# A change to a kernel

A Trainium2 kernel in Tile for eight cores. Each change is traced through the code before it is run; then its result is given, and at the end why.

## The reference

~~~python
import numpy as np
import jax
import jax.numpy as jnp
def _softmax(x, axis=-1):
    return jax.nn.softmax(x, axis=axis)
def _gelu(x):
    return jax.nn.gelu(x, approximate=True)
def _silu(x):
    return jax.nn.silu(x)
def _sigmoid(x):
    return jax.nn.sigmoid(x)
def _layernorm(x, axis=-1, eps=1e-05):
    m = jnp.mean(x, axis=axis, keepdims=True)
    v = jnp.var(x, axis=axis, keepdims=True)
    return (x - m) / jnp.sqrt(v + eps)
def _scatter_add(tgt, idx, src, axis=0):
    return tgt.at[idx].add(src)
def _segment_sum(src, seg, n):
    return jax.ops.segment_sum(src, seg, n)
kernel_name = 'mk_adaln_ffn_d1_seqx_r8_eb8bde'
def setup_float32(seed: int=0):
    np.random.seed(seed)
    _w = jnp.asarray
    def _rec_inputs():
        import jax
        import jax.numpy as jnp
        _rk = jax.random.key(0)
        x = -1.394e-06 + 0.9999 * jax.random.normal(jax.random.fold_in(_rk, 1), (128, 32, 256), jnp.float32)
        _lenS = 32 - jax.random.randint(jax.random.fold_in(_rk, 7), (128,), 0, max(1, 32 // 4) + 1, jnp.int32)
        _lenS2 = 32 - jax.random.randint(jax.random.fold_in(_rk, 8), (128,), 0, max(1, 32 // 4) + 1, jnp.int32)
        cond_2048 = -0.00499425 + 1.0058 * jax.random.normal(jax.random.fold_in(_rk, 11), (128, 256), jnp.float32)
        return (x, cond_2048)
    x, cond_2048 = _rec_inputs()
    def _L0_cond_setup():
        import jax, jax.numpy as jnp
        import numpy as np
        B, T, D = (16, 128, 256)
        key = jax.random.key(0)
        k0, k1, k2, k3 = jax.random.split(key, 4)
        scale = 1.0 / np.sqrt(D)
        return {'initial_state': jax.random.normal(k0, (B, D), jnp.float32), 'inputs': jax.random.normal(k1, (B, T, D), jnp.float32), 'W_ih': jax.random.normal(k2, (D, 3 * D), jnp.float32) * scale, 'W_hh': jax.random.normal(k3, (D, 3 * D), jnp.float32) * scale, 'b_ih': jnp.zeros((3 * D,), jnp.float32), 'b_hh': jnp.zeros((3 * D,), jnp.float32)}
    _L0_cond_all = _L0_cond_setup()
    _L0_cond_in = {k: v for k, v in _L0_cond_all.items() if k in ('W_ih', 'W_hh', 'b_ih', 'b_hh')}
    del _L0_cond_all
    def _L0_ffn_setup():
        import jax, jax.numpy as jnp
        import numpy as np
        GROUP_SIZE = 64
        def ternary_quant(w_fp32, g=GROUP_SIZE):
            w = w_fp32.astype(jnp.bfloat16)
            w_g = w.reshape(-1, g)
            scale = jnp.clip(jnp.mean(jnp.abs(w_g), axis=-1, keepdims=True), 1e-08, None)
            q = jnp.clip(jnp.round(w_g / scale), -1, 1)
            w_hat = (q * scale).reshape(w.shape)
            return w + jax.lax.stop_gradient(w_hat - w)
        def rms_norm(x):
            eps = jnp.finfo(x.dtype).eps.astype(jnp.float32)
            xf = x.astype(jnp.float32)
            inv = jax.lax.rsqrt(jnp.mean(xf * xf, axis=-1, keepdims=True) + eps)
            return (xf * inv).astype(x.dtype)
        key = jax.random.key(0)
        k1, k2, k3 = jax.random.split(key, 3)
        B, S, D = (2, 256, 256)
        H = 4 * D
        x = jax.random.normal(k1, (B, S, D), dtype=jnp.float32).astype(jnp.bfloat16)
        w_gate_up = jax.random.normal(k2, (2 * H, D), dtype=jnp.float32) * 0.02
        w_proj = jax.random.normal(k3, (D, H), dtype=jnp.float32) * 0.02
        return {'x': x, 'w_gate_up': w_gate_up, 'w_proj': w_proj}
    _L0_ffn_all = _L0_ffn_setup()
    _L0_ffn_in = {k: v for k, v in _L0_ffn_all.items() if k in ('w_gate_up', 'w_proj')}
    del _L0_ffn_all
    return {'x': x, 'cond_2048': cond_2048, 'L0_cond_W_ih': _L0_cond_in['W_ih'], 'L0_cond_W_hh': _L0_cond_in['W_hh'], 'L0_cond_b_ih': _L0_cond_in['b_ih'], 'L0_cond_b_hh': _L0_cond_in['b_hh'], 'L0_ffn_w_gate_up': _L0_ffn_in['w_gate_up'], 'L0_ffn_w_proj': _L0_ffn_in['w_proj']}
def reference_float32(x, cond_2048, L0_cond_W_ih, L0_cond_W_hh, L0_cond_b_ih, L0_cond_b_hh, L0_ffn_w_gate_up, L0_ffn_w_proj):
    import jax
    import jax.numpy as jnp
    def _L0_cond_ref(initial_state, inputs, W_ih, W_hh, b_ih, b_hh):
        import jax, jax.numpy as jnp
        import numpy as np
        B, T, D = (16, 128, 256)
        def cell(h, x):
            gi = x @ W_ih + b_ih
            gh = h @ W_hh + b_hh
            i_r, i_z, i_n = jnp.split(gi, 3, axis=-1)
            h_r, h_z, h_n = jnp.split(gh, 3, axis=-1)
            r = jax.nn.sigmoid(i_r + h_r)
            z = jax.nn.sigmoid(i_z + h_z)
            n = jnp.tanh(i_n + r * h_n)
            h_new = (1.0 - z) * n + z * h
            return (h_new, h_new)
        xs = jnp.swapaxes(inputs, 0, 1)
        _, hs = jax.lax.scan(cell, initial_state, xs)
        return jnp.swapaxes(hs, 0, 1)
    def _L0_ffn_ref(x, w_gate_up, w_proj):
        import jax, jax.numpy as jnp
        import numpy as np
        GROUP_SIZE = 64
        def ternary_quant(w_fp32, g=GROUP_SIZE):
            w = w_fp32.astype(jnp.bfloat16)
            w_g = w.reshape(-1, g)
            scale = jnp.clip(jnp.mean(jnp.abs(w_g), axis=-1, keepdims=True), 1e-08, None)
            q = jnp.clip(jnp.round(w_g / scale), -1, 1)
            w_hat = (q * scale).reshape(w.shape)
            return w + jax.lax.stop_gradient(w_hat - w)
        def rms_norm(x):
            eps = jnp.finfo(x.dtype).eps.astype(jnp.float32)
            xf = x.astype(jnp.float32)
            inv = jax.lax.rsqrt(jnp.mean(xf * xf, axis=-1, keepdims=True) + eps)
            return (xf * inv).astype(x.dtype)
        wq_gu = ternary_quant(w_gate_up)
        gu = jnp.einsum('bsd,hd->bsh', x, wq_gu)
        gate, up = jnp.split(gu, 2, axis=-1)
        h = jax.nn.silu(gate) * up
        hn = rms_norm(h)
        wq_p = ternary_quant(w_proj)
        return jnp.einsum('bsh,dh->bsd', hn, wq_p)
    x = x + _L0_ffn_ref(_L0_cond_ref(cond_2048, x, L0_cond_W_ih, L0_cond_W_hh, L0_cond_b_ih, L0_cond_b_hh), L0_ffn_w_gate_up, L0_ffn_w_proj)
    return x
_drawn_inputs = setup_float32
def setup_float32(seed=0):
    import zlib
    import numpy as np
    out = dict(_drawn_inputs(seed))
    spreads = {'L0_cond_b_ih': (0.0, 0.1), 'L0_cond_b_hh': (0.0, 0.1)}
    factors = {}
    for name, (base, spread) in spreads.items():
        noise = np.random.default_rng([zlib.crc32(name.encode()), seed]).standard_normal(out[name].shape)
        drawn = base * np.exp(spread * noise) if base else spread * noise
        out[name] = jnp.asarray(drawn.astype(out[name].dtype))
    for name, factor in factors.items():
        out[name] = (out[name] * factor).astype(out[name].dtype)
    return out
def setup_inputs():
    return {k: jnp.asarray(v).astype(jnp.bfloat16) for k, v in setup_float32(0).items()}
def reference(**inputs):
    out = reference_float32(**{k: v.astype(jnp.float32) for k, v in inputs.items()})
    return jax.tree.map(lambda v: v.astype(jnp.bfloat16), out)
~~~

## The kernel

This version passes the check below. Lines that stand in the diff are not repeated here, as marked.

~~~python
import concourse.bass as bass
import concourse.tile as tile
from concourse import mybir
F32 = mybir.dt.float32
BF = mybir.dt.bfloat16
ACTF = mybir.ActivationFunctionType
ALU = mybir.AluOpType
ET = mybir.EngineType
B, T, D, H = 16, 32, 256, 1024
EPS = 1.1920928955078125e-07
CORES = ("core_a", "core_b", "hbm")
def input_shard_spec():
    return {
        "x": (CORES, None, None),
        "cond_2048": (CORES, None),
        "L0_ffn_w_gate_up": (CORES, None),
        "L0_ffn_w_proj": (None, CORES),
    }
def kernel(tc, ins, outs):
    nc = tc.nc
    x, cond = ins["x"], ins["cond_2048"]
    w_ih, w_hh = ins["L0_cond_W_ih"], ins["L0_cond_W_hh"]
    b_ih, b_hh = ins["L0_cond_b_ih"], ins["L0_cond_b_hh"]
    w_gu, w_pj = ins["L0_ffn_w_gate_up"], ins["L0_ffn_w_proj"]
    out = outs[0]
    group = [list(range(8))]
    with (
        tc.sbuf_pool(name="const", bufs=1) as cp,
        tc.sbuf_pool(name="work", bufs=4) as wp,
        tc.psum_pool(name="ring", bufs=1) as rp,
        tc.psum_pool(name="psum", bufs=3) as pp,
    ):
        ident = cp.tile([128, 128], BF, name="ident")
        xt = [cp.tile([128, 256], BF, name=f"xt{c}") for c in range(4)]
        wih = cp.tile([128, 2, 768], BF, name="wih")
        whh_rz = cp.tile([128, 2, 512], BF, name="whh_rz")
        whh_n = cp.tile([128, 2, 256], BF, name="whh_n")
        whv = cp.tile([128, 2, 2, 256], BF, name="whv")
        ct = cp.tile([B, 256], BF, name="ct")
        bias = cp.tile([128, 128], BF, name="bias")
        wn = cp.tile([128, 12, 64], BF, name="wn")
        x2 = cp.tile([128, 2, T * B], BF, name="x2")
        x4 = cp.tile([128, 2, T * B], BF, name="x4")
        hT = cp.tile([128, 2, T * B], BF, name="hT")
        h0 = cp.tile([128, 2, B], BF, name="h0")
        H0 = cp.tile([128, 2, B], BF, name="H0")
        ws_gu = cp.tile([128, 512], BF, name="ws_gu")
        ws_pj = cp.tile([128, 256], BF, name="ws_pj")
        ev_gu = cp.tile([128, 8, 512], BF, name="ev_gu")
        ev_pj = cp.tile([128, 8, 256], BF, name="ev_pj")
        eye2 = cp.tile([128, 12], BF, name="eye2")
        selRZ = cp.tile([128, 2, 2, B], BF, name="selRZ")
        selN = cp.tile([128, 2, B, 2], BF, name="selN")
# ... lines 54 to 65 stand in the diff
        Zb = rp.tile([128, 16, 2, B], F32, name="Zb")
        spare = rp.tile([128, 512], F32, name="spare")
        Nb = [rp.tile([128, 8, 2, B, 2], F32, name=f"Nb{i}") for i in range(2)]
        nc.vector.memset(busy[:], 0.0)
        nc.vector.memset(bias[:], 0.0)
        def xsrc(t0, n):
            return x[:, t0 : t0 + n, :].rearrange("b t d -> t b d")
        def wsrc(w, lo, hi):
            return w[:, lo:hi].rearrange("(k p) n -> p k n", p=128)
        nc.sync.dma_start(out=wih[:], in_=wsrc(w_ih, 0, 768))
        nc.scalar.dma_start(out=ct[:], in_=cond[:, :])
        nc.gpsimd.dma_start(out=bias[6:12, :], in_=b_hh[:].rearrange("(m p) -> m p", p=128))
        nc.sync.dma_start(out=xt[0][:], in_=xsrc(0, 8))
        nc.scalar.dma_start(out=bias[0:6, :], in_=b_ih[:].rearrange("(m p) -> m p", p=128))
        nc.sync.dma_start(out=whh_rz[:], in_=wsrc(w_hh, 0, 512))
        nc.scalar.dma_start(out=whh_n[:], in_=wsrc(w_hh, 512, 768))
        nc.sync.dma_start(
            out=wn[:, 0:8, :].rearrange("p (a g) e -> p a (g e)", a=2),
            in_=w_gu[:, :].rearrange("(a p) d -> p a d", p=128),
        )
        nc.sync.dma_start(
            out=wn[:, 8:12, :].rearrange("p (a g) e -> p a (g e)", a=2),
            in_=w_pj[:, :].rearrange("(a p) h -> p a h", p=128),
        )
        for c in range(1, 4):
            nc.sync.dma_start(out=xt[c][:], in_=xsrc(8 * c, 8))
        for i, (t0, n) in enumerate(groups):
            if n == 8:
                xtail[i] = xt[t0 // 8]
            else:
                xtail[i] = cp.tile([n * B, 256], BF, name=f"xtail{i}")
                nc.sync.dma_start(out=xtail[i][:], in_=xsrc(t0, n))
        nc.vector.memset(warm[:], 0.0)
        nc.vector.memset(ident[:], 0.0)
        nc.vector.memset(eye2[:], 0.0)
        nc.scalar.activation(out=warm[:], in_=warm[:], func=ACTF.Silu)
        nc.gpsimd.affine_select(
            out=ident[:], in_=ident[:], compare_op=ALU.not_equal, fill=1.0,
            base=0, pattern=[[-1, 128]], channel_multiplier=1,
        )
        nc.gpsimd.affine_select(
# ... lines 107 to 113 stand in the diff
        def rows(lo, n):
            return eye2[:, lo : lo + n].unsqueeze(2).to_broadcast([128, n, B])
        nc.vector.tensor_tensor(out=selRZ[:].rearrange("p g m b -> p (g m) b"), in0=rows(0, 4), in1=rows(6, 4), op=ALU.add)
        nc.vector.tensor_copy(out=selN[:, :, :, 0], in_=rows(10, 2))
        nc.vector.scalar_tensor_tensor(out=selN[:, :, :, 1], in0=rows(4, 2), scalar=2.0, in1=rows(10, 2),
                                       op0=ALU.mult, op1=ALU.add)
        with (
            tc.collective(
                replica_groups=group,
                shared_outs=[ev_gu[:], ev_pj[:]] + [r[:] for r in recv],
                sems=2 + len(groups),
            ) as cc,
            tc.manual_schedule(engines={ET.PE, ET.Activation, ET.DVE, ET.Pool}),
        ):
            def mm(o, lhsT, rhs, start=False):
                nc.tensor.matmul(o, lhsT=lhsT, rhs=rhs, start=start, stop=False, skip_group_check=True)
            def keep_warm(cols):
                while cols > 0:
# ... lines 132 to 138 stand in the diff
                for k in range(2):
                    nc.tensor.transpose(p[:, k, :], xt[c][:, k * 128 : (k + 1) * 128], ident[:])
                return p
            def gi(g, t0, n, par=None, start=False):
                ts = slice(t0 * B, (t0 + n) * B)
                q = t0 % 16
                items = []
                for m in range(2):
                    for k in range(2):
                        def one(m=m, k=k):
                            w = wih[:, k, g * 256 + m * 128 : g * 256 + m * 128 + 128]
                            st = start and m == 0 and k == 0
                            if g == 2:
                                src = x4[:, k, ts].rearrange("p (t s b) -> p t s b", s=2, b=B)[:, :, par, :]
                                mm(Nb[par][:, q // 2 : (q + n) // 2, m, :, 1], w, src, start=st)
                            else:
                                src = x2[:, k, ts].rearrange("p (t b) -> p t b", b=B)
                                mm((Rb if g == 0 else Zb)[:, q : q + n, m, :], w, src, start=st)
                        items.append((max(32, n * B // (2 if g == 2 else 1)), one))
                return items
            def bias_mm(g, t0, n, par=None):
                q = t0 % 16
                if g == 2:
                    mm(Nb[par][:, q // 2 : (q + n) // 2].rearrange("p t m b s -> p t (m b s)"), bias[:],
                       selN[:].rearrange("p m b s -> p (m b s)").unsqueeze(1).to_broadcast([128, n // 2, 64]))
                else:
                    mm((Rb if g == 0 else Zb)[:, q : q + n].rearrange("p t m b -> p t (m b)"), bias[:],
                       selRZ[:, g].rearrange("p m b -> p (m b)").unsqueeze(1).to_broadcast([128, n, 32]))
            def refill(g, t0, n, par=None):
                q = t0 % 16
                if g == 2:
                    o = Nb[par][:, q // 2 : (q + n) // 2].rearrange("p t m b s -> p t (m b s)")
                    i = tN[:].rearrange("p m b s -> p (m b s)").unsqueeze(1).to_broadcast([128, n // 2, 64])
                else:
                    o = (Rb if g == 0 else Zb)[:, q : q + n].rearrange("p t m b -> p t (m b)")
                    i = tRZ[:, g].rearrange("p m b -> p (m b)").unsqueeze(1).to_broadcast([128, n, 32])
                nc.scalar.copy(o, i)
            def wb(g, half, m, k):
                ms = slice(m * 128, m * 128 + 128)
                if half:
                    return whv[:, k, 0 if g == 0 else 1, ms]
                if g == 2:
                    return whh_n[:, k, ms]
                return whh_rz[:, k, g * 256 + m * 128 : g * 256 + m * 128 + 128]
            def hr(t, half, v):
                for m in range(2):
                    for k in range(2):
                        mm(Rb[:, t % 16, m, :], wb(0, half, m, k), v[:, k, :])
            def hn(t, half, v):
                for m in range(2):
                    for k in range(2):
                        mm(Nb[t % 2][:, (t % 16) // 2, m, :, :], wb(2, half, m, k),
                           v[:, k, :].unsqueeze(2).to_broadcast([128, B, 2]))
            def hz(t, v):
                for m in range(2):
# ... lines 194 to 202 stand in the diff
                gr = [q for q, (g0, gn) in enumerate(groups) if g0 <= t0 < g0 + gn][0]
                off = (t0 - groups[gr][0]) * B
                st = {}
                def pe(a):
                    if a == 0:
                        st["g"] = pp.tile([128, 2, nj, nt], F32, name="g")
                    j = j0 + a
                    for s in range(2):
                        for k in range(2):
                            o = k * 256 + (j % 2) * 128
# ... lines 213 to 291 stand in the diff
                cc.remote_dma_broadcast_einops(recv[i][:], ot[:nt], remote_sem=cc.sems[2 + i],
# ... lines 293 to 310 stand in the diff
                        if q[0][0] > budget:
                            break
                        budget -= q[0][0]
                        q.pop(0)[1]()
                    else:
# ... lines 316 to 322 stand in the diff
            wq = cp.tile([128, 12, 64], BF, name="wq")
            qwork, qdone = [], []
# ... lines 325 to 338 stand in the diff
                    while qwork and qwork[0][0] == kind and cost + qcost[kind] <= budget:
                        i1 = qwork.pop(0)[1] + 1
                        cost += qcost[kind]
                    budget -= cost
                    q = slice(2 * i0, 2 * i1)
                    if kind == "red":
                        nc.vector.tensor_reduce(out=asum[:, q], in_=wn[:, q], axis=mybir.AxisListType.X, op=ALU.add,
                                                apply_absolute_value=True)
# ... lines 347 to 362 stand in the diff
                for k in range(2):
                    for a in range(2):
                        nc.tensor.transpose(p[:, k * 256 + a * 128 : k * 256 + a * 128 + 128],
                                            w[:, a * 256 + k * 128 : a * 256 + k * 128 + 128], ident[:])
                act_q.insert(0, (300, lambda: (nc.scalar.copy(ws_gu[:, 256:512], p[:, 256:512]),
                                               pool_q.append(lambda: wgather(0, ev_gu, ws_gu)))))
                act_q.insert(0, (300, lambda: nc.scalar.copy(ws_gu[:, 0:256], p[:, 0:256])))
            def quant_pj():
                p = pp.tile([128, 256], BF, name="g")
                w = wq[:].rearrange("p g e -> p (g e)")
                for a in range(2):
                    nc.tensor.transpose(p[:, a * 128 : a * 128 + 128], w[:, 512 + a * 128 : 640 + a * 128], ident[:])
                act_q.insert(0, (300, lambda: (nc.scalar.copy(ws_pj[:], p[:]),
                                               pool_q.append(lambda: wgather(1, ev_pj, ws_pj)))))
            def wgather(i, ev, ws):
                cc.remote_dma_broadcast_einops(ev[:], ws[:], remote_sem=cc.sems[i], repeat="R p f -> S p R f")
                cc.wait_inc(cc.sems[i], 16, acquire=[ev[:]])
            keep_warm(3584)
            pc = pp.tile([128, 2, B], BF, name="g")
            for k in range(2):
                nc.tensor.transpose(pc[:, k, :], ct[:, k * 128 : (k + 1) * 128], ident[:B, :B])
            nc.vector.tensor_scalar_mul(H0[:], pc[:], 2.0)
            nc.vector.tensor_copy(h0[:], pc[:])
            p0 = x_transpose(0)
            for lo, hi in ((0, 64), (64, 128)):
                nc.vector.tensor_scalar_mul(x2[:, :, lo:hi], p0[:, :, lo:hi], 2.0)
                nc.scalar.mul(out=x4[:, :, lo:hi], in_=p0[:, :, lo:hi], mul=4.0)
            def now(items):
                for _, f in items:
                    f()
            def quarter(c):
                t0 = 4 * c
                for g, par in ((0, None), (2, 0), (2, 1), (1, None)):
                    gi_q[par] += gi(g, t0, 4, par) + [(128, lambda g=g, par=par: bias_mm(g, t0, 4, par))]
            now(gi(0, 0, 4, start=True))
            now(gi(2, 0, 4, 0, start=True))
            now(gi(1, 0, 4, start=True))
            bias_mm(0, 0, 4)
            wt, queued = None, set()
            fill, refills, later = [], [], []
            h_prev = h0[:]
            u = v = None
            ob = None
            for t in range(T):
                Rt, Nt, Zt = Rb[:, t % 16], Nb[t % 2][:, (t % 16) // 2], Zb[:, t % 16]
                trt = tr[t % 2]
                if t == 0:
                    hr(0, False, H0)
                    bias_mm(2, 0, 4, 0)
                    hn(0, False, H0)
                    bias_mm(1, 0, 4)
                    hz(0, H0)
                else:
                    hr(t, False, u)
                    hn(t, False, u)
                    hz(t, Hs)
                nc.scalar.activation(out=trt[:, :, :, 1], in_=Rt, func=ACTF.Tanh, scale=0.25)
                if t == 1:
# ... lines 421 to 427 stand in the diff
                tz = wp.tile([128, 2, B], F32, name="tz")
                nc.scalar.activation(out=tz[:], in_=Zt, func=ACTF.Tanh, scale=0.25)
                if refills:
                    a = refills.pop(0)
                    refill(*a)
# ... lines 433 to 440 stand in the diff
                                               op1=ALU.mult, reverse0=True)
                Hs = hT[:, :, t * B : (t + 1) * B]
                nc.vector.scalar_tensor_tensor(out=Hs, in0=v[:], scalar=1.0 if t == 0 else 0.5, in1=u[:],
                                               op0=ALU.mult, op1=ALU.add)
                if t == 0:
                    now(gi(2, 0, 4, 1, start=True))
                    bias_mm(2, 0, 4, 1)
                    for f in (qsign, qabs):
                        act_q.extend([(305, lambda f=f, p=p: f(slice(4 * p, 4 * p + 4))) for p in range(3)])
                if t in (1, 4, 6):
                    quarter({1: 1, 4: 2, 6: 3}[t])
                if 3 <= t <= 5:
                    p = x_transpose(t - 2)
                    cs = slice((t - 2) * 128, (t - 1) * 128)
                    act_q.insert(0, (300, lambda cs=cs, p=p: nc.scalar.mul(out=x2[:, :, cs], in_=p[:], mul=2.0)))
                    act_q.insert(0, (300, lambda cs=cs, p=p: nc.scalar.mul(out=x4[:, :, cs], in_=p[:], mul=4.0)))
                if t == 7:
                    pt = pp.tile([128, 128], F32, name="g")
                    mm(pt[:, 0:64], bias[:], selN[:].rearrange("p m b s -> p (m b s)"), start=True)
                    mm(pt[:, 64:128], bias[:], selRZ[:].rearrange("p g m b -> p (g m b)"))
                    act_q.append((160, lambda: nc.scalar.copy(tN[:].rearrange("p m b s -> p (m b s)"), pt[:, 0:64])))
                    act_q.append((160, lambda: nc.scalar.copy(tRZ[:].rearrange("p g m b -> p (g m b)"), pt[:, 64:128])))
                if t >= 8 and t % 4 == 0 and t + 8 < T:
                    fill.extend([(0, t + 8, 4), (1, t + 8, 4), (2, t + 8, 4, 0), (2, t + 8, 4, 1)])
                for j, a in enumerate(fill):
                    if a[0] != 2 or a[3] == t % 2:
# ... lines 467 to 484 stand in the diff
                spent = 0
                def run_gi(q):
                    n = 0
                    while q and spent + n < 500:
                        cost, f = q.pop(0)
# ... lines 490 to 517 stand in the diff
~~~

## The check

Each version is built for the chip and then run in the instruction-level simulator with its race detector on. The run must end, and the outputs must be finite and agree with the reference within bounds. A version can fail by a data race, a semaphore race, a deadlock, NaN or inf, wrong values, a read of memory that it has not written, or a refusal by the build. The simulator fills memory that was never written with NaN and refuses most reads of bytes that still belong to an earlier tile. Tile gives a tile its slot at its first write; tiles of one tag take their slots in the order in which the code first writes them, while other ready work may be reordered; a deadlock over slots is found when the kernel is built.

## Change 1, to the kernel above

~~~diff
--- before.py
+++ after.py
@@ -54,12 +54,11 @@
         tRZ = cp.tile([128, 2, 2, B], F32, name="tRZ")
         tN = cp.tile([128, 2, B, 2], F32, name="tN")
         tr = [cp.tile([128, 2, B, 2], F32, name=f"tr{i}") for i in range(2)]
-        ones = cp.tile([128, 1], BF, name="ones")
         mhalf = cp.tile([128, 1], F32, name="mhalf")
         warm = cp.tile([128, 8], F32, name="warm")
         busy = cp.tile([128, 512], BF, name="busy")
-        pieces = [(4 * i, 4, 4) for i in range(7)] + [(28, 3, 4), (31, 1, 4)]
-        groups = [(0, 8), (8, 8), (16, 8), (24, 4), (28, 4)]
+        pieces = [(4 * i, 4, 4) for i in range(5)] + [(t0, 2, 8) for t0 in range(20, 30, 2)] + [(30, 2, 4)]
+        groups = [(0, 8), (8, 8), (16, 6), (22, 4), (26, 4), (30, 2)]
         recv = [cp.tile([128, n, 256], BF, name=f"recv{i}") for i, (_, n) in enumerate(groups)]
         xtail = {}
         Rb = rp.tile([128, 16, 2, B], F32, name="Rb")
@@ -107,7 +106,6 @@
             out=eye2[:], in_=eye2[:], compare_op=ALU.not_equal, fill=2.0,
             base=0, pattern=[[-1, 12]], channel_multiplier=1,
         )
-        nc.vector.memset(ones[:], 1.0 / H)
         nc.vector.memset(mhalf[:], -0.5)
         for i in range(2):
             nc.vector.memset(tr[i][:], 0.0)
@@ -132,7 +130,7 @@
                     n = min(cols, 256)
                     mm(spare[:, 0:n], busy[:, 0:128], busy[:, 0:n], start=True)
                     cols -= n
-            pe_q, act_q, dve_q, pool_q = [], [], [], []
+            unit_q, proj_q, act_q, dve_q, pool_q = [], [], [], [], []
             gi_q = {None: [], 0: [], 1: []}
             def x_transpose(c):
                 p = pp.tile([128, 2, 128], BF, name="g")
@@ -194,9 +192,11 @@
                     for k in range(2):
                         mm(Zb[:, t % 16, m, :], wb(1, False, m, k), v[:, k, :])
             hm = [cp.tile([128, 8, n * B], BF, name=f"hm{i}") for i, (_, n) in enumerate(groups)]
-            sq = [cp.tile([128, 8, n * B], BF, name=f"sq{i}") for i, (_, n) in enumerate(groups)]
             todo = [8 * n for _, n in groups]
             live = [0]
+            clock = [0]
+            def mm_ns(cols):
+                return max(26, cols * 0.515)
             def unit(i, j0):
                 t0, n, nj = pieces[i]
                 nt = n * B
@@ -213,79 +213,48 @@
                             mm(st["g"][:, s, a, :], ev_gu[:, 4 * s + j // 2, o : o + 128], hT[:, k, t0 * B : t0 * B + nt],
                                start=a == 0 and s == 0 and k == 0)
                     if a == nj - 1:
-                        act_q.append((60 + nj * nt * 0.84, b))
-                def b():
-                    sl = wp.tile([128, nj, nt], BF, name="sl")
-                    nc.scalar.activation(out=sl[:], in_=st["g"][:, 0], func=ACTF.Silu, scale=0.5)
-                    hj = hm[gr][:, j0 : j0 + nj, off : off + nt]
-                    def c():
-                        nc.vector.tensor_mul(hj, sl[:], st["g"][:, 1])
-                        live[0] -= 1
-                        if gr == len(groups) - 1:
-                            for j in range(j0, j0 + nj) if t0 == T - 1 else ():
-                                pe_q.append((300, lambda j=j: proj_last(j), j == 0))
-                        else:
-                            act_q.append((310, d))
-                    def d():
-                        nc.scalar.activation(out=sq[gr][:, j0 : j0 + nj, off : off + nt], in_=hj, func=ACTF.Square)
-                        todo[gr] -= nj * n
-                        if todo[gr] == 0:
-                            pe_q[0:0] = [(288, lambda j=j: proj(gr, j), j == 0) for j in range(8)]
-                    dve_q.append((70 + nj * nt * 1.04, c))
-                return [(4 * max(48, nt), lambda a=a: pe(a), a == 0) for a in range(nj)]
-            po = {}
-            def proj(i, j):
-                t0, n = groups[i]
-                nt = n * B
-                if j == 0:
-                    po[i] = pp.tile([128, 257], F32, name="g")
-                    for jj in range(8):
-                        mm(po[i][:nt, 256:257], sq[i][:, jj, :], ones[:], start=jj == 0)
-                p = po[i]
-                mm(p[:nt, 0:256], hm[i][:, j, :], ev_pj[:, j, :])
-                if j == 0:
+                        act_q.append((60 + nj * nt * 0.84, silu))
+                def silu():
+                    st["sl"] = wp.tile([128, nj, nt], BF, name="sl")
+                    nc.scalar.activation(out=st["sl"][:], in_=st["g"][:, 0], func=ACTF.Silu, scale=0.5)
+                    dve_q.append((66 + nj * nt * 1.04, mul, lambda: True))
+                def mul():
+                    nc.vector.tensor_mul(hm[gr][:, j0 : j0 + nj, off : off + nt], st["sl"][:], st["g"][:, 1])
+                    live[0] -= 1
+                    todo[gr] -= nj * n
+                    if todo[gr] == 0 and gr < len(groups) - 1:
+                        proj_q.extend(group_work(gr))
+                return [(4 * mm_ns(nt), lambda a=a: pe(a), a == 0) for a in range(nj)]
+            def group_work(i):
+                nt = groups[i][1] * B
+                g = {}
+                def gram(j, last=True):
+                    if j == 0:
+                        g["p"] = spare if i == len(groups) - 1 else pp.tile([128, 512], F32, name="g")
+                    mm(g["p"][:nt, 256 : 256 + nt], hm[i][:, j, :], hm[i][:, j, :], start=j == 0)
+                    if j == 7:
+                        dve_q.append((66 + nt * 1.04, e, lambda: True))
+                def proj(j):
+                    mm(g["p"][:nt, 0:256], hm[i][:, j, :], ev_pj[:, j, :])
+                    if j == 7:
+                        dve_q.append((396, f, lambda: "e" in g and clock[0] >= g["e"] + 2))
+                def e():
+                    g["e"] = clock[0]
+                    dg = wp.tile([128, 128], F32, name="dg")
                     ms = wp.tile([128, 1], F32, name="ms")
-                    inv = wp.tile([128, 1], F32, name="inv")
+                    g["inv"] = wp.tile([128, 1], F32, name="inv")
+                    nc.vector.tensor_tensor_reduce(
+                        out=dg[:nt, :nt], in0=g["p"][:nt, 256 : 256 + nt], in1=ident[:nt, :nt], scale=1.0 / H,
+                        scalar=4 * EPS, op0=ALU.mult, op1=ALU.add, accum_out=ms[:nt])
+                    nc.gpsimd.tensor_tensor(out=g["inv"][:nt], in0=ms[:nt], in1=mhalf[:nt], op=ALU.pow)
+                def f():
                     ot = wp.tile([128, 256], BF, name="ot")
-                    st = {"f": f"{i}"}
-                    def e():
-                        nc.vector.tensor_scalar_add(ms[:nt], p[:nt, 256:257], 4 * EPS)
-                        nc.gpsimd.tensor_tensor(out=inv[:nt], in0=ms[:nt], in1=mhalf[:nt], op=ALU.pow)
-                    po[i, "v"] = (inv, ot)
-                    dve_q.insert(0, (75, e))
-                if j == 7:
-                    inv, ot = po[i, "v"]
-                    def f(h):
-                        cs = slice(128 * h, 128 * h + 128)
-                        nc.vector.scalar_tensor_tensor(out=ot[:nt, cs], in0=p[:nt, cs], scalar=inv[:nt],
-                                                       in1=xtail[i][:nt, cs], op0=ALU.mult, op1=ALU.add)
-                        if h:
-                            live[0] -= 1
-                            pool_q.append(lambda: send(i, ot))
-                    dve_q.append((260, lambda: f(0)))
-                    dve_q.append((260, lambda: f(1)))
-            def proj_last(j):
-                i = len(groups) - 1
-                nt = groups[i][1] * B
-                if j == 0:
-                    po["p"] = pp.tile([128, 256], F32, name="g")
-                    po["q"] = pp.tile([128, nt], F32, name="g")
-                p, q = po["p"], po["q"]
-                mm(q[:nt, :], hm[i][:, j, :], hm[i][:, j, :], start=j == 0)
-                if j % 4 == 3:
-                    for jj in range(j - 3, j + 1):
-                        mm(p[:nt, :], hm[i][:, jj, :], ev_pj[:, jj, :], start=jj == 0)
-                if j == 7:
-                    dg = wp.tile([128, nt], F32, name="dg")
-                    ms = wp.tile([128, 1], F32, name="ms")
-                    inv = wp.tile([128, 1], F32, name="inv")
-                    ot = wp.tile([128, 256], BF, name="ot")
-                    nc.vector.tensor_tensor_reduce(out=dg[:nt], in0=q[:nt, :], in1=ident[:nt, :nt], scale=1.0 / H,
-                                                   scalar=4 * EPS, op0=ALU.mult, op1=ALU.add, accum_out=ms[:nt])
-                    nc.gpsimd.tensor_tensor(out=inv[:nt], in0=ms[:nt], in1=mhalf[:nt], op=ALU.pow)
-                    nc.vector.scalar_tensor_tensor(out=ot[:nt], in0=p[:nt, :], scalar=inv[:nt], in1=xtail[i][:nt],
-                                                   op0=ALU.mult, op1=ALU.add)
+                    nc.vector.scalar_tensor_tensor(out=ot[:nt], in0=g["p"][:nt, 0:256], scalar=g["inv"][:nt],
+                                                   in1=xtail[i][:nt], op0=ALU.mult, op1=ALU.add)
+                    live[0] -= 1
                     pool_q.append(lambda: send(i, ot))
+                return ([(mm_ns(nt), lambda j=j: gram(j), j == 0) for j in range(8)]
+                        + [(mm_ns(256), lambda j=j: proj(j), False) for j in range(8)])
             def send(i, ot):
                 t0, n = groups[i]
                 nt = n * B
@@ -293,18 +262,28 @@
                                                repeat="R (t b) f -> S (R b) t f", sizes={"t": n, "b": B})
                 cc.wait_inc(cc.sems[2 + i], 16, acquire=[recv[i][:]])
                 nc.sync.dma_start(out=out[:, t0 : t0 + n, :], in_=recv[i][:])
-            left = [sum(16 * 2 * n * B for _, n, _ in pieces[:7]) + 4 * 2304]
-            def run_pe(budget):
+            def run_pe(q, budget):
                 b0 = budget
-                while pe_q and budget > 0:
-                    cost, f, need = pe_q[0]
+                while q and budget >= q[0][0]:
+                    cost, f, need = q[0]
                     if need and live[0] >= 3:
                         break
-                    pe_q.pop(0)
+                    q.pop(0)
                     live[0] += need
                     f()
                     budget -= cost
                 return b0 - budget
+            def run_dve(budget):
+                i = 0
+                while i < len(dve_q):
+                    cost, f, ready = dve_q[i]
+                    if cost <= budget and ready():
+                        dve_q.pop(i)
+                        f()
+                        budget -= cost
+                    else:
+                        i += 1
+                clock[0] += 1
             def flush(q, budget=None):
                 while q:
                     if budget is not None:
@@ -316,7 +295,6 @@
                         q.pop(0)()
             asum = cp.tile([128, 12], F32, name="asum")
             sc = cp.tile([128, 12], BF, name="scl")
-            hf = cp.tile([128, 12], F32, name="hf")
             sg = cp.tile([128, 12, 64], BF, name="sg")
             aw = cp.tile([128, 12, 64], BF, name="aw")
             m1 = cp.tile([128, 12, 64], BF, name="m1")
@@ -325,14 +303,14 @@
             for part, lo, hi in ((0, 0, 4), (1, 4, 6)):
                 qwork += [("red", i) for i in range(lo, hi)] + [("scales", part)]
                 qwork += [("cmp", i) for i in range(lo, hi)] + [("mul", i) for i in range(lo, hi)]
-            qcost = {"red": 133, "scales": 80, "cmp": 133, "mul": 67}
+            qcost = {"red": 133, "scales": 140, "cmp": 133, "mul": 67}
             def bc(v, q):
                 return v[:, q].unsqueeze(2).to_broadcast([128, q.stop - q.start, 64])
             def qsign(q):
                 nc.scalar.activation(out=sg[:, q], in_=wn[:, q], func=ACTF.Sign)
             def qabs(q):
-                nc.scalar.activation(out=aw[:, q], in_=wn[:, q], func=ACTF.Abs)
-            def quant(budget):
+                nc.scalar.activation(out=aw[:, q], in_=wn[:, q], func=ACTF.Abs, scale=2.0)
+            def quant(budget, ready):
                 while qwork and budget >= 66 + qcost[qwork[0][0]]:
                     kind, i0 = qwork.pop(0)
                     cost, i1 = 66 + qcost[kind], i0 + 1
@@ -347,16 +325,15 @@
                     elif kind == "scales":
                         q = slice(0, 8) if i0 == 0 else slice(8, 12)
                         nc.vector.tensor_scalar(out=sc[:, q], in0=asum[:, q], scalar1=1.0 / 64, scalar2=1e-8, op0=ALU.mult, op1=ALU.max)
-                        nc.vector.tensor_scalar_mul(hf[:, q], sc[:, q], 0.5)
                         for p in range(q.start, q.stop, 4):
                             p = slice(p, p + 4)
                             nc.gpsimd.tensor_tensor(out=sg[:, p], in0=sg[:, p], in1=bc(sc, p), op=ALU.mult)
                     elif kind == "cmp":
-                        nc.vector.tensor_tensor(out=m1[:, q], in0=aw[:, q], in1=bc(hf, q), op=ALU.is_gt)
+                        nc.vector.tensor_tensor(out=m1[:, q], in0=aw[:, q], in1=bc(sc, q), op=ALU.is_gt)
                     else:
                         nc.vector.tensor_mul(wq[:, q], m1[:, q], sg[:, q])
                         if i1 in (4, 6):
-                            qdone.append(i1)
+                            qdone.append((ready, i1))
             def quant_gu():
                 p = pp.tile([128, 512], BF, name="g")
                 w = wq[:].rearrange("p g e -> p (g e)")
@@ -421,7 +398,7 @@
                     for g, w in ((0, whh_rz[:, :, 0:256]), (1, whh_n[:])):
                         nc.vector.tensor_scalar_mul(whv[:, :, g, :], w, 0.5)
                 elif t:
-                    quant(480) if qwork else flush(dve_q, 480)
+                    quant(460, t) if qwork else run_dve(425)
                 nc.vector.tensor_tensor_scan(
                     out=Nt.rearrange("p m b s -> p (m b s)"), data0=trt[:].rearrange("p m b s -> p (m b s)"),
                     data1=Nt.rearrange("p m b s -> p (m b s)"), initial=0.0, op0=ALU.mult, op1=ALU.add)
@@ -433,8 +410,10 @@
                     later.append((t + 2, a))
                 v = wp.tile([128, 2, B], BF, name="v")
                 nc.vector.scalar_tensor_tensor(out=v[:], in0=tz[:], scalar=1.0, in1=h_prev, op0=ALU.add, op1=ALU.mult)
-                if True:
-                    quant(210) if qwork else flush(dve_q, 270)
+                if qwork:
+                    quant(210, t + 1)
+                else:
+                    run_dve(215)
                 nc.scalar.activation(out=Nt[:, :, :, 1], in_=Nt[:, :, :, 1], func=ACTF.Tanh, scale=0.25)
                 u = wp.tile([128, 2, B], BF, name="u")
                 nc.vector.scalar_tensor_tensor(out=u[:], in0=tz[:], scalar=1.0, in1=Nt[:, :, :, 1], op0=ALU.subtract,
@@ -467,18 +446,17 @@
                         refills.append(a)
                         fill.pop(j)
                         break
-                if 4 in qdone:
-                    qdone.remove(4)
-                    wt = t
-                    quant_gu()
-                if 6 in qdone:
-                    qdone.remove(6)
-                    quant_pj()
+                while qdone and qdone[0][0] <= t:
+                    if qdone.pop(0)[1] == 4:
+                        wt = t
+                        quant_gu()
+                    else:
+                        quant_pj()
                 for i, (t0, n, nj) in enumerate(pieces):
                     if i not in queued and t >= t0 + n and wt is not None and t >= wt + 5:
                         queued.add(i)
                         for j0 in range(0, 8, nj):
-                            pe_q.extend(unit(i, j0))
+                            unit_q.extend(unit(i, j0))
                 while later and later[0][0] <= t:
                     a = later.pop(0)[1]
                     gi_q[a[3] if a[0] == 2 else None] += gi(*a)
@@ -490,28 +468,36 @@
                         f()
                         n += cost
                     return n
-                spent += run_gi(gi_q[(t + 1) % 2])
-                if t >= 29:
-                    spent += run_pe(1700 - spent)
-                else:
-                    n = run_pe(left[0] / (30 - t))
-                    left[0] -= n
-                    spent += n
-                    spent -= n
-                spent += run_gi(gi_q[None])
-                keep_warm(int(800 - spent - (0 if t >= 29 else n)))
+                spent += run_gi(gi_q[(t + 1) % 2]) * 0.515
+                spent += run_pe(unit_q, 900 - spent)
+                spent += run_pe(proj_q, 900 - spent)
+                spent += run_gi(gi_q[None]) * 0.515
+                if t + 1 < T:
+                    keep_warm(int(2 * (410 - spent)))
                 flush(act_q, 620)
                 flush(pool_q)
                 if t + 1 < T:
                     hr(t + 1, t > 0, v)
                     hn(t + 1, t > 0, v)
                 h_prev = Hs
-            for i, (t0, n, nj) in enumerate(pieces):
-                if i not in queued:
-                    for j0 in range(0, 8, nj):
-                        pe_q.extend(unit(i, j0))
-            while pe_q or act_q or dve_q or pool_q:
-                run_pe(2100)
-                flush(act_q, 1e9)
-                flush(dve_q, 1e9)
-                flush(pool_q)
+            i = len(pieces) - 1
+            assert not unit_q and len(queued) == i
+            for j0 in range(0, 8, pieces[i][2]):
+                for _, f, _ in unit(i, j0):
+                    f()
+            run_dve(215)
+            flush(act_q, 1e9)
+            run_pe(proj_q, 1e9)
+            last = group_work(len(groups) - 1)
+            for lo, hi in ((0, 4), (4, 8)):
+                dve_q.pop(0)[1]()
+                for _, f, _ in last[lo:hi]:
+                    f()
+                if lo == 0:
+                    last[8][1]()
+            for _, f, _ in last[9:]:
+                f()
+            clock[0] += 10
+            run_dve(1e9)
+            run_dve(1e9)
+            flush(pool_q)
~~~

### Trace

1. Hunks in order:
- `ones` dropped. `pieces` becomes 11 entries ending in (30,2,4); `groups` becomes 6, so `recv`, `hm` and semaphores grow to 6.
- `memset(ones)` goes.
- `pe_q` splits into `unit_q` and `proj_q`.
- `sq` goes; `clock` and `mm_ns` arrive.
- `unit`: Square is removed; `silu`/`mul` remain, on tag "g" and tiles `sl`, `hm`.
- `group_work` replaces `proj` and `proj_last`: Gram matrix in columns 256.. of one bank, projection in 0:256, then closures `e` and `f`; the last group uses `spare`.
- `run_pe` takes a queue; `run_dve` is new, with a readiness test per entry.
- `hf` goes; `aw` becomes 2|w|, compared with `sc`; `qdone` carries a ready step.
- Main loop: new budgets and queues.
- Tail: a hand-ordered drain.

2. Quantisation. `scale=2.0` on Abs doubles a bf16 value exactly, and `hf` was 0.5·`sc`, so `2|w| > sc` is the same test. `sc` is bf16, `aw` bf16, both in SBUF. No read of `hf` is left. This closes.

3. Bank layout. `Rb` is 16·2·16·4 = 2048 bytes, and `Zb`, `spare`, both `Nb` fill one bank each: five, plus three of tag "g" is eight. The new [128,512] F32 tile is 2048 bytes, still one bank. Does the projection without `start` add onto stale data? The Gram j=0 matmul has `start=j == 0` and writes nt partitions, so it clears the whole bank on those quadrants; the Trainium skill (PSUM page) states that clear covers bank × quadrants written. nt is 128, 96, 64 or 32, and the projection writes the same nt partitions. Its first write therefore overwrites and later ones add. Closed by `mm(..., start=j == 0)` preceding every `proj`.

4. Operands of `e`: one PSUM input `g["p"]`, one SBUF input `ident`. The Pool `pow` reads `ms` and `mhalf`, both SBUF, with EPS included as the scalar. `f` has one PSUM tensor, a pointer scalar and `xtail` in SBUF. Legal by the one-PSUM-input rule. Every `xtail[i]` is loaded: n = 6, 4, 4, 2 get their own tile, of 96, 64, 64, 32 partitions.

5. Quantisation timing. Reds: 1 at t=0, 1 at t=1, 2 at t=2 (66+266=332 ≤ 460), then scales (206 ≤ 210). Compares: 3 at t=3. At t=4 one compare and two muls, then two muls: `qdone` gets (5,4). So `wt`=5, and units can start at t=10. The second part ends around t=6, leaving `qwork` empty from t=7.

6. Unit throughput. A `mul` costs 66+256·1.04 = 332, so one fits the 425 slot and none the 215 slot. `f` (396) needs the 425 slot too. Pieces 0–9 give 10+5 = 15 muls, plus four `f`s for groups 0–3: 19 against 21 slots (t=11..31). Does the assert `not unit_q and len(queued) == i` hold? Piece 9 (28,2) is queued at t=30; its PE cost is 8·104 = 832 ≤ 900, so its SiLU is flushed at t=30 and its `mul` comes at t=31. Piece 10 needs t>=32, so 10 are queued. The assert appears to hold.

7. Group 4 near the end. The t=31 `mul` makes `todo[4]` zero; `proj_q` receives group 4. PE runs 8 Grams (about 264) and 4 projections (about 527) within 900. `e4` is then in `dve_q`.

8. Tail, first part. Piece 10's two units run directly. `run_dve(215)` runs `e4` (66+67=133). `flush(act_q, 1e9)` runs both SiLUs and appends mulA, mulB. `run_pe(proj_q, 1e9)` finishes group 4 and appends `f4`. `dve_q` = [mulA, mulB, f4]. Does `dve_q.pop(0)[1]()` twice take the muls? With no leftover ahead of them, yes: group 3 finishes early enough to have its `f3` run by about t=30. `hm[5]` is written before each Gram half.

9. Tail, second part. After the second pop, Grams 4..7 run; `gram(7)` appends `e5`. Projections 1..7 follow and append `f5` with readiness `"e" in g and clock[0] >= g["e"] + 2`. Now `dve_q` = [f4, e5, f5]. No pop remains; only these lines follow:
`clock[0] += 10`, `run_dve(1e9)`, `run_dve(1e9)`, `flush(pool_q)`.

10. Run them with clock = C after the bump. First call: `f4` is ready because of the +10 and runs. `e5` is ready and runs, with `g["e"] = clock[0]`, so C. `f5` tests C >= C+2: false, so `i += 1`. The loop ends and `clock[0] += 1` (after the while, once per call) gives C+1. Second call: `f5` tests C+1 >= C+2: false. The clock becomes C+2, but no third call exists. `f5` stays in `dve_q`.

11. Could `e5` run before the +10? It is appended by `gram(7)`, in the second trip of the loop whose pop comes first; nothing between that and the bump drains `dve_q`. Could an unprinted line help? The whole tail, `run_dve`, `e` and `f` are printed. So the result does not rest on budgets or on steps 5–8.

12. Consequence. `f` is the only place that appends `send(i, ot)`. For group 5, (30,2), no broadcast is issued, nothing waits on `sems[7]`, and no DMA writes `out[:, 30:32, :]`. Other sends cover t 0..29. There is no wait left without its increment, since `wait_inc` is inside `send`; a hang does not follow. The output's last two time steps are never written.

13. Other places. `spare` for the last group: `if t + 1 < T` stops `keep_warm` at t=31, and the earlier warm matmuls are on the same engine, in program order. `ms`, `dg`, `inv` rotate through 4 slots of "work", with few groups in flight. No fault found there.

14. Weighing: the missing `f5` is certain on every schedule. Memory never written holds NaN, so the forecast is a non-finite output in the last two time steps. A refusal over an untouched shared `recv[5]`, or a report of unwritten memory, is a lesser possibility.

Verdict before the run: it produces NaN or inf (chance of passing: 4 in 100).

### Result

The version gave wrong values.

~~~text
AssertionError: relative error 2.947052e-01 > 2e-2
assert 0.2947052346658152 < 0.02
~~~

## Trying a fix

The message gives 2.947052e-01 against 2e-2. Step 10's unsent `f5` leaves two of 32 steps missing; were they zeros, they would give about 0.25, so likely more is wrong. The second fault: `run_gi` stops at `spent + n < 500`, and the change charges `unit_q` and `proj_q` before `run_gi(gi_q[None])`. With `wt`=5, R's items for steps 16..19 are queued at t=11, Z's at t=12. PE work then brings `spent` to 792, 792, 858, 858, 792 at t=11..15, so step 16's gates lack their input products. The old code subtracted `n` first. A repair can issue that queue ahead of PE work, leaving unit budgets, on which the tail's pops rest, alone; and bump the clock between the tail's calls, after `e5`.

~~~diff
--- before.py
+++ after.py
@@ -470,7 +470,8 @@
                     return n
                 spent += run_gi(gi_q[(t + 1) % 2]) * 0.515
+                n = run_gi(gi_q[None]) * 0.515
                 spent += run_pe(unit_q, 900 - spent)
                 spent += run_pe(proj_q, 900 - spent)
-                spent += run_gi(gi_q[None]) * 0.515
+                spent += n
                 if t + 1 < T:
                     keep_warm(int(2 * (410 - spent)))
@@ -498,6 +499,6 @@
             for _, f, _ in last[9:]:
                 f()
+            run_dve(1e9)
             clock[0] += 10
             run_dve(1e9)
-            run_dve(1e9)
             flush(pool_q)
~~~

Each four-step R or Z batch costs 256 and now meets a `spent` of at most about 66, so it is issued in the step that queues it. Unit and projection budgets stay as they were, so the assert and pop order should hold. The first tail call runs `e5`; after the bump the second runs `f4` and `f5`, and both are sent. The risk is a third fault hidden by these, such as a numeric one; it seems small. Chance of passing: 90 in 100.

The patched version passed the check.

The run confirms that the two hunks together cure the failure; neither ran alone, and the patched version was not run on a chip. The sums round up: 6·131.84 is 791, and 857 with the N items. "Each four-step R or Z batch costs 256" is false of `quarter`, where `bias_mm` makes it 384. It queues an R and a Z batch in one step and the N items then cost about 132, so the cap leaves the Z batch to the next step. That is before any unit and still in time. Given up: a step's PE work may pass 900. No assert yet checks that `dve_q` ends empty.

## Why change 1 failed

Two faults stand in the code, and the repair removes both. The message gives one error and does not divide it.

The first rule: whether work is emitted is decided when the kernel is built. Gate input matmuls issued after `Rt` and `Zt` were read are ordered after that read, so the step computes without them and no race exists. They have a deadline in steps, and a cap that counts other queues' work can make them miss it. Before the change, `spent -= n` kept unit work out of the cap for t below 29, and the inputs of the last steps were already queued by t=26.

The second rule: an entry held back by a readiness test needs a call that comes late enough. The old tail looped until every queue was empty; the new one makes a fixed number of calls. With the bump between them, the second call finds the clock at least 11 past `g["e"]`.

A chip would be harmed too: the emitted program itself lacks or misplaces this work.

The trace in hindsight. Steps 9 to 11 were right about `f5`, and the first number in the message does not contradict them. Step 14 went wrong in turning an unwritten output into NaN. The stated fill concerns the simulator's memory, and it was assumed to reach the output as compared. The finite error argues against that.

No step visited `while q and spent + n < 500` with the new `spent`. Step 6 counted PE costs up to 900 only to test the assert, and never carried them into the following `run_gi(gi_q[None])`. The printed lines showed it.

Step 13's "No fault found there" therefore left out the main loop's input queue. Step 1 also miscounts the semaphores: `sems=2 + len(groups)` makes eight, not six, which does not bear on the result. The patched version keeps the unit and projection budgets of the failing one, so the schedule of steps 6 to 8 still carries the tail's pops.

To carry over. When a change merges work queues under one budget at build time, recompute every later loop guard that reads the shared total, and check that each entry with a deadline is issued, and each entry behind a readiness test is run, before its result is used.
